# A change to a kernel

A Trainium2 kernel in raw Bass. Each change is traced through the code before it is run; then its result is given, and at the end why.

## The inputs

From the reference program:

~~~python
kernel_name = 'mk_macaron_d1_jaxref_r8_90f93d'
~~~

The reference program's inputs, by name, type and shape:

~~~text
L0_attn_input_sequence: float32 [4, 1024, 128]
L0_attn_Wk: float32 [128, 128]
L0_attn_bk: float32 [128]
L0_attn_gk: float32 [128]
L0_attn_betak: float32 [128]
L0_attn_Wq: float32 [128, 128]
L0_attn_bq: float32 [128]
L0_attn_gq: float32 [128]
L0_attn_betaq: float32 [128]
L0_attn_Wv: float32 [128, 128]
L0_attn_bv: float32 [128]
L0_attn_gv: float32 [128]
L0_attn_betav: float32 [128]
L0_ffn_wqkv: float32 [2, 128, 1536]
L0_ffn_q_scale: float32 [2, 64]
L0_ffn_k_scale: float32 [2, 64]
L0_ffn_wo: float32 [2, 512, 128]
L0_ffn_ln_g: float32 [2, 128]
L0_ffn_ln_b: float32 [2, 128]
L0_ffn_w1: float32 [2, 128, 682]
L0_ffn_b1: float32 [2, 682]
L0_ffn_w2: float32 [2, 341, 128]
L0_ffn_b2: float32 [2, 128]
~~~

## The kernel

This version passes the check below. Parts that the changes do not touch are left out, as marked.

~~~python
from contextlib import ExitStack
import numpy as np
import concourse.bass as bass
from concourse import mybir
ALU = mybir.AluOpType
ACT = mybir.ActivationFunctionType
AX = mybir.AxisListType.X
F32 = mybir.dt.float32
BF16 = mybir.dt.bfloat16
F32R = mybir.dt.float32r
P = 128
DIM = 128
HEADS = 8
DH = 64
WIN = 64
INNER = HEADS * DH
HID = DIM * 4 * 2 // 3
DEPTH = 2
SEQS = 4
SLEN = 1024
TILES = SLEN // P
ITERS = DEPTH * SEQS
NT = ITERS * TILES
PAIRS = HEADS // 2
CH = [(0, 128), (128, 128), (256, HID - 256)]
EPS = 1e-5
QK_SCALE = float(DH) ** 0.5
HALF = TILES // 2
# ... lines 29 to 31 left out
KQV, LN_OUT, LN_IN = 0, 3 * TILES, 4 * TILES
SLOTS = 5 * TILES
class Tile:
    def __init__(self, c, stack):
        self.c = c
        self.i = c % TILES
        self.first = stack * NT
    def count(self, back=0, every=1, unit=1):
        return ((self.c - back + self.first) // every + 1) * unit
    def loads(self):
        return self.c // TILES // SEQS + (self.first // NT * DEPTH + 1)
# ... lines 43 to 49 stand in the diff
            return Tile(c, stack) if 0 <= c < NT else None
        return f
    def burst_of(g):
        if (g - BURST) % TILES or g < BURST:
            return None
# ... lines 55 to 60 stand in the diff
    rope_d = nc.dram_tensor("rope_d", [DEPTH, P, TILES, 2, 2, DH], F32, kind="Internal").ap()
    qkv_d = nc.dram_tensor("qkv_d", [DEPTH, P, 2, 3 * INNER], F32, kind="Internal").ap()
    w1_d = nc.dram_tensor("w1_d", [DEPTH, P, 2, 2 * HID], F32, kind="Internal").ap()
    mid = nc.dram_tensor("mid", [SEQS, SLEN, DIM], F32, kind="Internal").ap()
    with ExitStack() as ctx:
        def sb(name, shape, dt=F32):
            return ctx.enter_context(nc.sbuf_tensor(name, shape, dt))
        def ps(name, cols):
            return ctx.enter_context(nc.psum_tensor(name, [P, cols], F32))
        def sem(name):
            return ctx.enter_context(nc.semaphore(name))
        def sems(name, n):
            return [sem(f"{name}{k}") for k in range(n)]
# ... lines 74 to 77 left out
        zeros = sb("zeros", [P, DIM])
        mhalf = sb("mhalf", [P, HEADS])
        epsilon = sb("epsilon", [P, HEADS])
# ... lines 81 to 92 left out
        w_kqv = sb("w_kqv", [P, 3, DIM])
        b_kqv = sb("b_kqv", [P, 3 * DIM])
        kq_gb = sb("kq_gb", [P, 4])
        v_gb = sb("v_gb", [P, 2, DIM])
        x_att = sb("x_att", [P, TILES, DIM])
        x_mid = sb("x_mid", [P, TILES, DIM])
        x_b2 = sb("x_b2", [P, TILES, DIM])
        x_new = sb("x_new", [P, TILES, DIM])
        h = sb("h", [P, 4, DIM])
        hT = sb("hT", [P, 2, 2, P])
        sq = sb("sq", [P, 2 * INNER])
# ... lines 104 to 107 left out
        rope_c = sb("rope_c", [P, 2 * INNER])
        rope_s = sb("rope_s", [P, 2 * INNER])
        q_r = sb("q_r", [P, 2, INNER])
        k_a = sb("k_a", [P, INNER])
        k_r = sb("k_r", [P, 2, INNER])
        qT = sb("qT", [P, 2, PAIRS, P])
        kT = sb("kT", [P, PAIRS, 4, WIN])
# ... lines 115 to 117 left out
        shift = sb("shift", [P, 2, HEADS])
        probs = sb("probs", [P, 2, HEADS, P])
        rsums = sb("rsums", [P, 2, HEADS])
        pT = sb("pT", [P, HEADS, P])
# ... lines 122 to 128 left out
        h2n = sb("h2n", [P, 2, DIM])
        h2T = sb("h2T", [P, 2, SLEN])
        gelu = sb("gelu", [P, 2, HALF * P])
# ... lines 132 to 144 stand in the diff
        QK = ps("QK", 1024)
        VB = ps("VB", 512)
        SC = ps("SC", 1024)
        TO = ps("TO", 1536)
        TT, OB = TO[:, 0:1024], TO[:, 1024:1536]
        s_w = sem("s_w")
        s_zero = sem("s_zero")
# ... lines 152 to 161 left out
        s_rope = sems("s_rope", TILES)
# ... lines 163 to 200 left out
        s_h2 = sems("s_h2", 4)
# ... lines 202 to 212 left out
        s_w2 = sem("s_w2")
        s_xn = sem("s_xn")
# ... lines 215 to 247 stand in the diff
        half_step = (x_att, x_mid, x_b2, sq)
        y_in = gelu[:].rearrange("p a (t c) -> p (a t) c", c=DIM)
        rope_raw = probs[:].rearrange("p b h k -> p (b h k)")
        staged = act2[:].rearrange("p a b c -> p (a b c)")
# ... lines 252 to 256 left out
        rope_of = [(rope[:, 0:HALF].rearrange("p t a b d -> p t (a b d)"),
                    rope[:, HALF:TILES].rearrange("p t a b d -> p t (a b d)")),
                   tuple(buf[:].rearrange("p (t m) -> p t m", m=4 * DH) for buf in (rope_c, rope_s))]
        qkv_of = [(w_qkv[:, 0, :], w_qkv[:, 1, :]),
                  (own_cols[:, third:2 * third], prev_cols[:, 2 * INNER + third:2 * INNER + 2 * third])]
# ... lines 262 to 267 stand in the diff
            for k, (a, b) in enumerate(((0, 0), (0, 1), (1, 0))):
                last = mm(dst, fr(left(a)), fr(right(b)), start=(k == 0), stop=(k == 2))
            return last
        def flat(buf):
            return buf[:].rearrange("p t c -> p (t c)") if len(buf.shape) == 3 else buf[:]
        def tokens(buf):
            return buf[:] if len(buf.shape) == 3 else buf[:].rearrange("p (t c) -> p t c", t=TILES)
        def banks(k):
            src = TT if k % 2 == 0 else QK
# ... lines 277 to 282 left out
        def rows(ap):
            return ap.rearrange("(t p) c -> p t c", p=P)
# ... lines 285 to 287 left out
        def _(sp):
# ... lines 289 to 329 left out
            def moves(tile):
# ... lines 331 to 335 left out
                if t := tile(WO):
                    i, k = t.i, t.i % 4
                    need(sp, s_xm, t.count())
                    sp.dma_start(h2[:, k, 0:64], x_mid[:, i, 0:64]).then_inc(s_h2[k], 16)
                    sp.dma_start(h2[1:128, k, 64:128], x_mid[0:127, i, 64:128]).then_inc(s_h2[k], 16)
                    before = x_mid[127:128, i - 1, 64:128] if i else zeros[0:1, 0:64]
                    sp.dma_start(h2[0:1, k, 64:128], before).then_inc(s_h2[k], 16)
            def store(l, s, n):
                for half in range(2):
                    need(sp, s_xn, n * 2 + (half + 1))
                    a, b = half * HALF, (half + 1) * HALF
                    sp.dma_start(rows(stream[l + 1, s, 1 + a * P:1 + b * P, :]), x_new[:, a:b, :]).then_inc(s_st, 16)
            def stack(k):
                first = k * ITERS
                def iteration(n, at=(), after_burst=None):
                    l, s = divmod(n, SEQS)
                    for j in range(TILES):
                        def tile(skew):
                            c = n * TILES + j - skew
# ... lines 355 to 360 stand in the diff
                                do()
                        moves(tile)
                        if j == BURST - TILES and n:
                            lb, sb_ = divmod(n - 1, SEQS)
                            store(lb, sb_, n - 1 + first)
                            if after_burst:
                                after_burst()
                def wait_tile(s_, n, unit=1):
                    need(sp, s_, (n + k * NT + 1) * unit)
                if k == 0:
                    load_wo(0)
                    for s in range(SEQS):
                        sp.wait_ge(g_y, s + 1)
                        sp.dma_start(rows(stream[0, s, 1:, :]), arrived[s][:]).then_inc(g_sto, 16)
                    sp.wait_ge(s_lo, 4)
                    store_tables(1)
                    sp.wait_ge(s_w, N_CONST)
                    sp.wait_ge(s_b1, 1)
# ... lines 379 to 385 stand in the diff
                    sp.wait_ge(s_ffnw, 96 - 15)
                    store_tables(0)
                for n in range(1, SEQS - 1):
                    iteration(n)
# ... lines 390 to 403 left out
                iteration(SEQS, [(0, rope_after(5)), (1, rope_after(6)), (2, after_qkv), (2, rope_after(7)), (6, after_wo)],
                          lambda: load_ffn(1))
                for n in range(SEQS + 1, ITERS):
                    iteration(n)
                for g in range(NT, LAST + 1):
                    moves(lambda skew: Tile(g - skew, k) if 0 <= g - skew < NT else None)
                store(1, SEQS - 1, first + ITERS - 1)
# ... lines 411 to 447 stand in the diff
            def transpose(dst, src):
                return nc.tensor.transpose(dst, src, ident[:])
            pe.wait_ge(s_w, N_CONST)
            pe.wait_ge(s_cast, 2)
            for l in range(DEPTH):
                for g in range(2):
                    for c, (at, n) in enumerate(CH):
# ... lines 455 to 459 left out
            def probs_transposed(t, half):
                pe.wait_ge(s_p, t.count(unit=2) + (half - 1))
# ... lines 462 to 485 left out
            def step(stack):
# ... lines 487 to 572 left out
            def ffn(tile, n):
                last_in = tile(FFN_IN)
                pe.wait_ge(s_ffnw, last_in.loads() * 96 - 15)
                def w1_pair(k):
                    half, c = divmod(k, 3)
                    at, m = CH[c]
# ... lines 579 to 586 left out
                    for dst, col in ((g, HID + at), (a, at)):
                        product(mm, dst[0:m], lambda x: w_1[:, x, col:col + m],
                                lambda x: h2T[:, x, half * 512:half * 512 + 512]).then_inc(s_w1, 1)
                def w2_half(half):
                    dst = VB if half == 0 else OB
                    pe.wait_ge(s_act2, n * 6 + (3 * half + 3))
# ... lines 593 to 597 left out
                    for q in range(HALF):
                        for c, (at, m) in enumerate(CH):
                            last = mm(dst[:, q * DIM:q * DIM + DIM], act2[0:m, half, c, q * P:q * P + P],
# ... lines 601 to 603 left out
                    w1_pair(k)
                w2_half(0)
# ... lines 606 to 659 stand in the diff
            v = nc.vector
            v.memset(zeros[:], 0.0).then_inc(s_zero, 1)
            v.memset(v_prev[:, 0, :], 0.0).then_inc(s_zero, 1)
# ... lines 663 to 677 stand in the diff
                    last = v.tensor_scalar(dst[:, k, :], src[:, k, :], mv_g[:, m, 0:1], rs_g[:, m:m + 1],
                                           ALU.subtract, ALU.mult)
                return last
            dve.wait_ge(s_zero, ZEROED)
            for s in range(SEQS):
                dve.wait_ge(g_in[s], 16)
# ... lines 684 to 691 stand in the diff
            dve.wait_ge(s_w, N_CONST)
            v.tensor_copy(ident_b[:], ident[:]).then_inc(s_cast, 1)
            v.tensor_copy(mask_b[:], mask_f[:]).then_inc(s_cast, 1)
            def rotation(l, i, n):
                at = i % HALF
                return v.tensor_tensor(rope_of[l][i // HALF][:, at:at + n], rope_raw.rearrange("p (t m) -> p t m", t=TILES)[:, i:i + n],
                                       gains[:, l].rearrange("p a b d -> p (a b d)").unsqueeze(1).to_broadcast([P, n, 4 * DH]),
                                       ALU.mult)
            for l in (1, 0):
                if l:
                    for i in (0, HALF):
                        rotation(l, i, HALF).then_inc(s_lo, 1)
# ... lines 704 to 720 left out
            def highest(t, half):
                dve.wait_ge(s_s, t.count())
                v.tensor_reduce(top[:, t.i % 2, 4 * half:4 * half + 4],
                                SC[:, half * 512:half * 512 + 512].rearrange("q (h k) -> q h k", h=4),
                                AX, ALU.max).then_inc(s_mx, 1)
            def shifted(t, half):
                hd = slice(4 * half, 4 * half + 4)
                dve.wait_ge(s_mx, t.count(unit=2) + (half - 1))
                v.scalar_tensor_tensor(out=shift[:, t.i % 2, hd], in0=top[:, t.i % 2, hd], scalar=-1.0,
                                       in1=qgain[:, t.i % 2, :].rearrange("p (c e) -> p e c", e=2)[:, half], op0=ALU.mult, op1=ALU.mult).then_inc(s_sh, 1)
            def clipped(t):
# ... lines 732 to 734 left out
                need(dve, s_qg, t.count(back=2))
                v.tensor_scalar(clip2[:, b, 0:8], norm2[:, b, 0:8], 1e-24, QK_SCALE ** -2,
                                ALU.max, ALU.mult).then_inc(s_cl, 1)
            def step(tile, burst, before):
                if before is not None:
# ... lines 740 to 745 stand in the diff
                        v.tensor_tensor(x_new[:, half * HALF:half * HALF + HALF, :], src,
                                        x_b2[:, half * HALF:half * HALF + HALF, :], ALU.add).then_inc(s_xn, 1)
# ... lines 748 to 753 left out
                if t := tile(WO):
# ... lines 755 to 758 left out
                    v.tensor_tensor(x_mid[:, i, :], OB[:, 0:DIM], x_att[:, i, :], ALU.add).then_inc(s_xm, 1)
# ... lines 760 to 762 left out
                if t := tile(QKV):
# ... lines 764 to 767 left out
                    for m, signal in ((0, s_q), (1, s_k)):
                        dve.wait_ge(signal, t.count())
                        src = qk(QK[:, :])[:, m]
# ... lines 771 to 806 left out
                if t := tile(TH):
# ... lines 808 to 812 left out
                    v.tensor_tensor(fr(hT[:, b, 1, :]), VB[:, 0:P], hT[:, b, 0, :], ALU.subtract).then_inc(s_hl, 1)
                if t := tile(FFN_IN):
                    dve.wait_ge(s_h2T, t.count())
                    own = slice(t.i * P, t.i * P + P)
                    v.tensor_tensor(fr(h2T[:, 1, own]), VB[:, P:2 * P], h2T[:, 0, own], ALU.subtract).then_inc(s_h2l, 1)
                if burst is not None:
                    n = burst
                    for k in range(6):
                        half, c = divmod(k, 3)
# ... lines 822 to 824 left out
                        v.scalar_tensor_tensor(out=act2[0:m, half, c, :], in0=banks(k)[0][0:m], scalar=b_1[0:m, c:c + 1],
                                               in1=gelu[0:m, k % 2, :], op0=ALU.add, op1=ALU.mult).then_inc(s_act2, 1)
            dve.wait_ge(s_tab, 6 * 16)
            dve.wait_ge(s_qkvw, 1)
# ... lines 829 to 899 stand in the diff
                v.scalar_tensor_tensor(out=flat(kept[s]), in0=flat(half_step[s]), scalar=0.5, in1=flat(kept[s]),
                                       op0=ALU.mult, op1=ALU.add).then_inc(g_x2, 1)
        @block.scalar
        def _(act):
            def copy(dst, src):
                return nc.scalar.activation(dst, src, ACT.Copy)
            def exponentials(t, half):
                b = t.i % 2
                act.wait_ge(s_sh, t.count(unit=2) + (half - 1))
                for hd in range(4 * half, 4 * half + 4):
                    last = nc.scalar.activation(probs[:, b, hd, :], SC[:, hd * P:hd * P + P], ACT.Exp,
                                                bias=shift[:, b, hd:hd + 1], scale=qgain[:, b, hd % 4 * 2 + half:hd % 4 * 2 + half + 1])
                last.then_inc(s_p, 1)
            def step(tile, burst, before):
# ... lines 914 to 952 left out
                if t := tile(ATT):
                    act.wait_ge(s_to, t.count())
                    need(act, s_y, t.count(back=1))
                    copy(oT[:], OB[:].rearrange("d (c t) -> d c t", c=PAIRS)).then_inc(s_oT, 1)
                if burst is not None:
                    n = burst
                    for k in range(6):
# ... lines 960 to 964 left out
                        nc.scalar.activation(gelu[0:m, k % 2, :], banks(k)[1][0:m], ACT.Gelu,
                                             bias=b_1[0:m, 3 + c:4 + c]).then_inc(s_gelu, 1)
            act.wait_ge(s_w, N_CONST)
            for l in (1, 0):
                copy(fr(qkv_of[l][0]), qkv_raw[l]).then_inc(s_hi, 1)
                act.wait_ge(s_fold, 1)
                copy(fr(w1_of[l][0]), w_1ln[:, l, :]).then_inc(s_hi, 1)
            act.wait_ge(s_tab, 6 * 16)
            act.wait_ge(s_zero, ZEROED)
# ... lines 974 to 1004 stand in the diff
            pool.wait_ge(s_zero, ZEROED)
            def rstd(slot, lot):
                own = slice(slot, slot + TILES)
                pool.wait_ge(g_mv, lot)
                g.tensor_tensor(ve_g[:, own], mv_g[:, own, 1], epsilon[:, 0:TILES], ALU.add).then_inc(g_ve, 1)
                pool.wait_ge(g_ve, lot)
                g.tensor_tensor(rs_g[:, own], ve_g[:, own], mhalf[:, 0:TILES], ALU.pow).then_inc(g_rs, 1)
# ... lines 1012 to 1017 left out
            def step(tile, burst, before):
                if t := tile(FFN_IN):
                    i, b = t.i, t.i % 2
                    need(pool, s_mv2, t.count())
                    g.tensor_tensor(ve2[:, b, :], mv2[:, b, 1:2], epsilon[:, 0:1], ALU.add).then_inc(s_ve2, 1)
# ... lines 1023 to 1030 left out
                if t := tile(QKV + 1):
                    b = t.i % 2
                    pool.wait_ge(s_cl, t.count(unit=2) - 1)
                    g.tensor_tensor(rnorm[:, b, :], clip2[:, b, 8:16], mhalf[:, 0:8], ALU.pow).then_inc(s_rn, 1)
# ... lines 1035 to 1037 left out
                    g.tensor_tensor(k_r[:, b, :].rearrange("p (h d) -> p h d", h=HEADS),
                                    k_a[:].rearrange("p (h d) -> p h d", h=HEADS),
                                    rnorm[:, b, :].unsqueeze(2).to_broadcast([P, HEADS, DH]), ALU.mult).then_inc(s_kr, 1)
                    pool.wait_ge(s_cl, t.count(unit=2))
                    need(pool, s_p, t.count(back=2, unit=2))
                    g.tensor_tensor(qgain[:, b, :], clip2[:, b, 0:8], mhalf[:, 0:8], ALU.pow).then_inc(s_qg, 1)
                if t := tile(QKV):
                    b = t.i % 2
                    pool.wait_ge(s_rot, t.count())
                    need(pool, s_tqk, t.count(back=2, unit=2))
                    g.tensor_tensor(q_r[:, b, :], rope_c[:, 0:512], rope_s[:, 0:512], ALU.add).then_inc(s_qr, 1)
                    need(pool, s_kr, t.count(back=1))
# ... lines 1050 to 1071 stand in the diff
    half_idx = np.arange(0, DH, 2, dtype=f)
    inv_freq = (f(1.0) / np.power(f(10000.0), half_idx / f(DH))).astype(f)
# ... lines 1074 to 1077 left out
    scale = np.power(base[None, :], power[:, None]).astype(f)
# ... lines 1079 to 1087 left out
    own, prev = (c <= r), (c >= r)
# ... lines 1089 to 1094 left out
    return (np.ascontiguousarray(rope), np.ascontiguousarray(mask), np.eye(P, dtype=f))
# ... lines 1096 to 1124 left out
~~~

## The check

Each version is built for the chip and then run in the instruction-level simulator with its race detector on. The run must end, and the outputs must be finite and agree with the reference within bounds. A version can fail by a data race, a semaphore race, a deadlock, NaN or inf, wrong values, a read of memory that it has not written, or a refusal by the build. The simulator fills memory that was never written with NaN and refuses most reads of bytes that still belong to an earlier tile. The race detector takes semaphore waits and drains, with what follows from them, as order. Queue order serves between TensorE's matmuls and transposes, except in the row-tile case below; on another engine it does not order a compute instruction's write after an earlier compute instruction's read, whatever the distance. It also counts as data races, when nothing orders them, two engines on one PSUM bank and 32-partition quadrant, reads included; two matmuls from different row tiles of one tiling mode into one bank and quadrant; and two Pool instructions in which different Q7 cores both read or both write the same 16 partitions, the cores being counted from each operand's start partition. A wait on an engine's compute instruction covers its earlier compute instructions. Most reads of SBUF or PSUM bytes last written under another tensor's name are refused, padding included.

## Change 1, to the kernel above

~~~diff
--- before.py
+++ after.py
@@ -43,7 +43,7 @@
 def need(eng, sem, count):
     if count > 0:
         eng.wait_ge(sem, count)
-def pipeline(step, stack):
+def pipeline(step, stack, after_two=None):
     def tile_of(g):
         def f(skew):
             c = g - skew
@@ -55,6 +55,15 @@
         return (g - BURST) // TILES + stack * ITERS
     for g in range(LAST + 2):
         step(tile_of(g), burst_of(g), burst_of(g - 1))
+        if g == 1 and after_two:
+            after_two()
+AHEAD = TILES + 1
+ROWS = SEQS * TILES
+def row(g):
+    return (g, *divmod(g, TILES)) if 0 <= g < ROWS else None
+def prepared(g, j):
+    s, r = divmod(g + AHEAD - j, TILES)
+    return s if r == 0 and 0 <= s < SEQS else None
 def build(nc, x_in, w_attn, b_attn, kq_gain, v_gain, wqkv, qk_gain, wo_in, ln_gb, w1_in, b1_in, w2_in,
           b2_in, rope_in, mask_in, ident_in, out):
     stream = nc.dram_tensor("stream", [DEPTH + 1, SEQS, SLEN + 1, DIM], F32, kind="Internal").ap()
@@ -132,13 +141,16 @@
         act2 = sb("act2", [P, 2, 3, HALF * P])
         v_g = sb("v_g", [P, TILES, DIM])
         x_2 = sb("x_2", [P, TILES, DIM])
+        x_2b = sb("x_2b", [P, TILES, DIM])
         pT2 = sb("pT2", [P, TILES, P])
         st_g = sb("st_g", [P, SLOTS, 6])
         mv_g = sb("mv_g", [P, SLOTS, 2])
         ve_g = sb("ve_g", [P, SLOTS])
         rs_g = sb("rs_g", [P, SLOTS])
+        mn_g = sb("mn_g", [P, SLOTS])
+        nb_g = sb("nb_g", [P, SLOTS])
+        minus = sb("minus", [P, TILES])
         fence = sb("fence", [P, 1])
-        mx_g = sb("mx_g", [P, 2])
         nm_g = sb("nm_g", [P, 2])
         sm_g = sb("sm_g", [P, 2])
         rl_g = sb("rl_g", [P, 2])
@@ -215,33 +227,48 @@
         s_st = sem("s_st")
         g_in = sems("g_in", SEQS)
         g_fin = sems("g_fin", SEQS)
-        g_ld = sem("g_ld")
-        g_x1 = sem("g_x1")
         g_st = sem("g_st")
         g_mv = sem("g_mv")
         g_ve = sem("g_ve")
         g_rs = sem("g_rs")
         g_y = sem("g_y")
+        g_sto = sem("g_sto")
+        g_ld = sem("g_ld")
+        g_x1 = sem("g_x1")
+        g_sti = sem("g_sti")
+        g_mvi = sem("g_mvi")
+        g_rsi = sem("g_rsi")
+        g_nbi = sem("g_nbi")
+        g_yn = sem("g_yn")
         g_xy = sem("g_xy")
         g_ty = sem("g_ty")
         g_yT = sem("g_yT")
         g_pr = sem("g_pr")
         g_z = sem("g_z")
+        g_stk = sem("g_stk")
+        g_mvk = sem("g_mvk")
+        g_rsk = sem("g_rsk")
+        g_nbk = sem("g_nbk")
         g_zn = sem("g_zn")
-        g_vg = sem("g_vg")
         g_tk = sem("g_tk")
         g_kT = sem("g_kT")
+        g_vg = sem("g_vg")
         g_s = sem("g_s")
-        g_mx = sem("g_mx")
         g_nm = sem("g_nm")
         g_p = sem("g_p")
         g_tp = sem("g_tp")
-        g_pTv = sem("g_pTv")
-        g_pTa = sem("g_pTa")
+        g_pT = sem("g_pT")
         g_o = sem("g_o")
         g_rl = sem("g_rl")
         g_x2 = sem("g_x2")
-        g_sto = sem("g_sto")
+        g_sto2 = sem("g_sto2")
+        g_mvo = sem("g_mvo")
+        g_rso = sem("g_rso")
+        g_nbo = sem("g_nbo")
+        g_on = sem("g_on")
+        g_mid = sems("g_mid", SEQS)
+        g_new = sems("g_new", SEQS)
+        g_out = sem("g_out")
         block = ctx.enter_context(nc.Block())
         arrived = (x_att, x_mid, x_b2, x_2)
         kept = (v_g, x_2, pT2, pT)
@@ -262,6 +289,11 @@
         w1_of = [(w_1[:, 0, :], w_1[:, 1, :]),
                  tuple(buf[:].rearrange("p b n -> p (b n)")[:, 0:2 * HID] for buf in (q_r, k_r))]
         y_T = q_r[:].rearrange("p b n -> p (b n)")
+        z = act2[:].rearrange("p a b c -> p (a b c)").rearrange("p (i m) -> p i m", i=TILES)
+        k_T = (rope_c[:], kT[:].rearrange("d c s k -> d (c s k)"))
+        q_T = (rope_s[:], sq[:])
+        v_n = (v_g[:], qT[:].rearrange("p b c t -> p (b c t)").rearrange("p (t c) -> p t c", c=DIM))
+        x_o = (x_2, x_2b)
         def fr(ap):
             return ap.bitcast(F32R)
         def product(mm, dst, left, right):
@@ -355,6 +387,8 @@
                             return Tile(c, k) if 0 <= c < NT else None
                         if j == 0 and l > 0:
                             need(sp, s_st, (first - 1 + n) * 32 + 16)
+                        if j == 0 and l == 0 and k == 1:
+                            sp.wait_ge(g_new[s], 16)
                         loads(tile(0), l, s)
                         for when, do in at:
                             if when == j:
@@ -379,7 +413,13 @@
                     load_ffn(0, whole=False)
                     sp.wait_ge(g_sto, 16 * SEQS)
                     sp.wait_ge(s_st, 16)
-                iteration(0)
+                def last_of_attention():
+                    attention_stores(SEQS - 1)
+                    sp.wait_ge(g_o, ROWS)
+                    for s in range(SEQS - 1):
+                        sp.wait_ge(g_mid[s], 16)
+                        sp.dma_start(tokens(kept[s]), rows(mid[s])).then_inc(g_fin[s], 16)
+                iteration(0, [(2, last_of_attention)] if k else ())
                 if k == 0:
                     sp.wait_ge(s_rope[TILES - 1], 1)
                     sp.wait_ge(s_qkvw, 1)
@@ -411,37 +451,34 @@
             stack(0)
             stack_done(sp, 0)
             def attention_loads(s):
+                need(sp, g_x1, s)
                 sp.dma_start(x_att[:], rows(x_in[s])).then_inc(g_ld, 16)
                 sp.dma_start(x_b2[:], rows(stream[DEPTH, s, 1:, :])).then_inc(g_ld, 16)
-            def attention(s, more):
-                if more:
-                    sp.wait_ge(g_x1, s + 1)
-                    attention_loads(s + 1)
+            def attention_stores(s):
                 sp.wait_ge(g_x2, (s + 1) * TILES)
-                sp.dma_start(rows(mid[s]), x_2[:]).then_inc(g_sto, 16)
-                sp.wait_ge(g_y, s * 2 + (SEQS + 2))
-                sp.dma_start(rows(stream[0, s, 1:, :]), x_new[:]).then_inc(g_sto, 16)
+                sp.dma_start(rows(mid[s]), x_o[s % 2][:]).then_inc(g_mid[s], 16)
+                sp.wait_ge(g_on, s + 1)
+                sp.dma_start(rows(stream[0, s, 1:, :]), x_new[:]).then_inc(g_new[s], 16)
             attention_loads(0)
             load_qkv(0)
             load_wo(0)
             for i in range(TILES):
                 load_rope(0, i)
             load_ffn(0)
-            with sp.Fori(0, SEQS - 1) as s:
-                attention(s, True)
-            attention(SEQS - 1, False)
-            sp.wait_ge(g_sto, SEQS * 3 * 16)
+            for s in range(1, SEQS):
+                attention_loads(s)
             for s in range(SEQS - 1):
-                sp.dma_start(tokens(kept[s]), rows(mid[s])).then_inc(g_fin[s], 16)
+                attention_stores(s)
+            sp.wait_ge(g_x1, SEQS)
             stack(1)
             stack_done(sp, 1)
             sp.dma_start(tokens(kept[SEQS - 1]), rows(mid[SEQS - 1])).then_inc(g_fin[SEQS - 1], 16)
             for s in range(SEQS):
                 sp.dma_start(tokens(half_step[s]), rows(stream[DEPTH, s, 1:, :])).then_inc(g_fin[s], 16)
             for s in range(SEQS):
-                sp.wait_ge(g_x2, SEQS * TILES + s + 1)
-                sp.dma_start(rows(out[s]), tokens(kept[s])).then_inc(g_sto, 16)
-            sp.wait_ge(g_sto, SEQS * 4 * 16)
+                sp.wait_ge(g_x2, ROWS + s + 1)
+                sp.dma_start(rows(out[s]), tokens(kept[s])).then_inc(g_out, 16)
+            sp.wait_ge(g_out, SEQS * 16)
         @block.tensor
         def _(pe):
             mm = nc.tensor.matmul
@@ -606,54 +643,90 @@
                 w2_half(1)
             pipeline(step(0), 0)
             stack_done(pe, 0)
-            with pe.Fori(0, SEQS) as s:
-                pe.wait_ge(g_y, s * 2 + (SEQS + 1))
-                for i in range(TILES):
-                    last = transpose(TT[:, i * P:i * P + P], y_in[:, i, :])
+            def projected(s, i):
+                if i == 0:
+                    pe.wait_ge(g_yT, s * 2 + 2)
+                else:
+                    pe.wait_ge(g_z, s * TILES + i)
+                mm(VB[:, 0:384], y_T[:, i * P:i * P + P],
+                   w_kqv[:, :, :].rearrange("p a b -> p (a b)"), start=True, stop=True).then_inc(g_pr, 1)
+            def y_turned(s, half):
+                if half == 0:
+                    pe.wait_ge(g_yn, s + 1)
+                    need(pe, g_kT, s * 4)
+                else:
+                    pe.wait_ge(g_yT, s * 2 + 1)
+                for i in range(HALF):
+                    last = transpose(VB[:, i * P:i * P + P], y_in[:, half * HALF + i, :])
                 last.then_inc(g_ty, 1)
-                pe.wait_ge(g_yT, s + 1)
-                for i in range(TILES):
-                    if i >= 2:
-                        pe.wait_ge(g_z, s * TILES + (i - 1))
-                    mm(QK[:, i % 2 * 512:i % 2 * 512 + 384], y_T[:, i * P:i * P + P],
-                       w_kqv[:, :, :].rearrange("p a b -> p (a b)"), start=True, stop=True).then_inc(g_pr, 1)
-                zn = act2[:].rearrange("p a b c -> p (a b c)").rearrange("p (i m) -> p i m", i=TILES)
-                for m, dst in ((0, TT), (1, SC)):
+            def z_turned(s, m, half):
+                n = 2 * m + half
+                if half == 0:
                     pe.wait_ge(g_zn, s * 3 + (m + 1))
-                    for i in range(TILES):
-                        last = transpose(dst[:, i * P:i * P + P], zn[:, i, m * DIM:m * DIM + DIM])
-                    last.then_inc(g_tk, 1)
-                pe.wait_ge(g_kT, s * 2 + 2)
-                for i in range(TILES + 2):
-                    if i < TILES:
-                        dst = QK if i % 2 else SC
-                        if i >= 2:
-                            pe.wait_ge(g_p, s * TILES + (i - 1))
-                        for m in range(2):
-                            last = mm(dst[:, m * 512:m * 512 + 512], rope_c[:, i * P:i * P + P],
-                                      rope_s[:, m * 512:m * 512 + 512], start=True, stop=True)
-                        last.then_inc(g_s, 1)
-                    if 0 <= (k := i - 1) < TILES:
-                        pe.wait_ge(g_p, s * TILES + (k + 1))
-                        if k:
-                            pe.wait_ge(g_pTv, s * TILES + k)
-                            pe.wait_ge(g_pTa, s * TILES + k)
-                        for m in range(TILES):
-                            last = transpose(TT[:, m * P:m * P + P], probs[:, k % 2, m, :])
-                        last.then_inc(g_tp, 1)
-                    if 0 <= (k := i - 2):
-                        pe.wait_ge(g_pTv, s * TILES + (k + 1))
-                        pe.wait_ge(g_pTa, s * TILES + (k + 1))
-                        if k >= 2:
-                            pe.wait_ge(g_x2, s * TILES + (k - 1))
-                        if k == 0:
-                            pe.wait_ge(g_vg, s * 2 + 2)
-                        dst = OB if k % 2 else VB
-                        src = pT2 if k % 2 else pT
-                        for m in range(TILES):
-                            last = mm(dst[:, 0:DIM], src[:, m, :], v_g[:, m, :], start=(m == 0), stop=(m == TILES - 1))
-                        last.then_inc(g_o, 1)
-                pe.wait_ge(g_x2, s * TILES + TILES)
+                if n:
+                    pe.wait_ge(g_kT, s * 4 + n)
+                else:
+                    pe.wait_ge(g_z, s * TILES + TILES)
+                for i in range(HALF):
+                    last = transpose(VB[:, i * P:i * P + P], z[:, half * HALF + i, m * DIM:m * DIM + DIM])
+                last.then_inc(g_tk, 1)
+            for g in range(-AHEAD, ROWS + 2):
+                if t := row(g):
+                    g, s, i = t
+                    dst = QK if g % 2 else SC
+                    if i == 0:
+                        pe.wait_ge(g_kT, s * 4 + 4)
+                    need(pe, g_p, g - 1)
+                    for m in range(2):
+                        last = mm(dst[:, m * 512:m * 512 + 512], k_T[s % 2][:, i * P:i * P + P],
+                                  q_T[s % 2][:, m * 512:m * 512 + 512], start=True, stop=True)
+                    last.then_inc(g_s, 1)
+                if (s := prepared(g, 2)) is not None:
+                    y_turned(s, 1)
+                if (s := prepared(g, 3)) is not None:
+                    projected(s, 1)
+                if (s := prepared(g, 4)) is not None:
+                    projected(s, 4)
+                if (s := prepared(g, 5)) is not None:
+                    projected(s, 7)
+                if (s := prepared(g, 7)) is not None:
+                    z_turned(s, 0, 1)
+                if (s := prepared(g, 8)) is not None:
+                    z_turned(s, 1, 1)
+                if t := row(g - 1):
+                    k, s, i = t
+                    pe.wait_ge(g_p, k + 1)
+                    need(pe, g_pT, k)
+                    for m in range(TILES):
+                        last = transpose(TT[:, m * P:m * P + P], probs[:, k % 2, m, :])
+                    last.then_inc(g_tp, 1)
+                if (s := prepared(g, 3)) is not None:
+                    projected(s, 2)
+                if (s := prepared(g, 4)) is not None:
+                    projected(s, 5)
+                if t := row(g - 2):
+                    k, s, i = t
+                    pe.wait_ge(g_pT, k + 1)
+                    need(pe, g_x2, k)
+                    if i == 0:
+                        pe.wait_ge(g_vg, s * 2 + 2)
+                    src = pT2 if k % 2 else pT
+                    for m in range(TILES):
+                        last = mm(OB[:, 0:DIM], src[:, m, :], v_n[s % 2][:, m, :], start=(m == 0), stop=(m == TILES - 1))
+                    last.then_inc(g_o, 1)
+                if (s := prepared(g, 1)) is not None:
+                    y_turned(s, 0)
+                if (s := prepared(g, 2)) is not None:
+                    projected(s, 0)
+                if (s := prepared(g, 3)) is not None:
+                    projected(s, 3)
+                if (s := prepared(g, 4)) is not None:
+                    projected(s, 6)
+                if (s := prepared(g, 6)) is not None:
+                    z_turned(s, 0, 0)
+                if (s := prepared(g, 7)) is not None:
+                    z_turned(s, 1, 0)
+            pe.wait_ge(g_x2, ROWS)
             pipeline(step(1), 1)
         @block.vector
         def _(dve):
@@ -663,15 +736,16 @@
             v.memset(b_1all[:], 0.0).then_inc(s_zero, 1)
             v.memset(mhalf[:], -0.5).then_inc(s_zero, 1)
             v.memset(epsilon[:], EPS).then_inc(s_zero, 1)
+            v.memset(minus[:], -1.0).then_inc(s_zero, 1)
             def stats(tile, slot):
                 return v.bn_stats(st_g[:, slot, :], tile)
-            def stats_fence(n):
-                dve.wait_ge(g_st, n * 2 - 1)
-                v.tensor_copy(fence[:], zeros[:, 0:1]).then_inc(g_st, 1)
-            def aggregate(n, slot):
-                for k in range(slot, slot + n):
+            def stats_fence(signal, n):
+                dve.wait_ge(signal, n * 2 - 1)
+                v.tensor_copy(fence[:], zeros[:, 0:1]).then_inc(signal, 1)
+            def aggregate(slot):
+                for k in range(slot, slot + TILES):
                     last = v.bn_aggr(mv_g[:, k, :], st_g[:, k, :])
-                last.then_inc(g_mv, 1)
+                return last
             def normalise(dst, src, slot):
                 for k in range(TILES):
                     m = slot + k
@@ -684,8 +758,8 @@
                 for k in range(TILES):
                     last = stats(arrived[s][:, k, :], s * TILES + k)
                 last.then_inc(g_st, 1)
-                stats_fence(s + 1)
-                aggregate(TILES, s * TILES)
+                stats_fence(g_st, s + 1)
+                aggregate(s * TILES).then_inc(g_mv, 1)
             for s in range(SEQS):
                 dve.wait_ge(g_rs, s + 1)
                 normalise(arrived[s], arrived[s], s * TILES).then_inc(g_y, 1)
@@ -740,6 +814,8 @@
                     for half in range(2):
                         dve.wait_ge(s_w2, before * 2 + (half + 1))
                         if half == 0:
+                            if before == ITERS:
+                                dve.wait_ge(g_new[SEQS - 1], 16)
                             dve.wait_ge(s_xb2, tile(FFN_IN + 1).count())
                             dve.wait_ge(s_st, before * 32 + 16)
                         src = (VB if half == 0 else OB)[:, :].rearrange("p (t c) -> p t c", t=HALF)
@@ -829,71 +905,85 @@
             v.memset(v_own[:, :, :].rearrange("p t (h d) -> p (t h) d", d=DH + 1)[:, :, DH:DH + 1], 1.0).then_inc(s_vone, 1)
             pipeline(step, 0)
             stack_done(dve, 0)
-            with dve.Fori(0, SEQS) as s:
-                lot, rs = s * 3 + SEQS, s * 5 + SEQS
-                dve.wait_ge(g_ld, s * 32 + 32)
-                v.scalar_tensor_tensor(out=flat(x_mid), in0=flat(x_b2), scalar=0.5, in1=flat(x_att),
-                                       op0=ALU.mult, op1=ALU.add).then_inc(g_x1, 1)
-                dve.wait_ge(g_x1, s + 1)
-                for k in range(TILES):
-                    last = stats(x_mid[:, k, :], LN_IN + k)
-                last.then_inc(g_st, 1)
-                stats_fence(lot + 1)
-                aggregate(TILES, LN_IN)
-                dve.wait_ge(g_rs, rs + 1)
-                normalise(y_in, x_mid, LN_IN).then_inc(g_y, 1)
-                z = act2[:].rearrange("p a b c -> p (a b c)").rearrange("p (i m) -> p i m", i=TILES)
-                for i in range(TILES + 1):
-                    if i < TILES:
-                        dve.wait_ge(g_pr, s * TILES + (i + 1))
-                        v.tensor_tensor(z[:, i, :], QK[:, i % 2 * 512:i % 2 * 512 + 384], b_kqv[:], ALU.add).then_inc(g_z, 1)
-                    if i:
-                        dve.wait_ge(g_z, s * TILES + i)
-                        for m in range(3):
-                            last = stats(z[:, i - 1, m * DIM:m * DIM + DIM], KQV + m * TILES + i - 1)
-                last.then_inc(g_st, 1)
-                stats_fence(lot + 2)
+            def shifted_in(s, i):
+                dve.wait_ge(g_pr, s * TILES + (i + 1))
+                if i == 0:
+                    need(dve, g_tk, s * 4)
+                    need(dve, g_vg, s * 2 - 1)
+                v.tensor_tensor(z[:, i, :], VB[:, 0:384], b_kqv[:], ALU.add).then_inc(g_z, 1)
+            def z_stats(s, i):
+                dve.wait_ge(g_z, s * TILES + (i + 1))
                 for m in range(3):
-                    aggregate(TILES, KQV + m * TILES)
-                for m in range(3):
-                    dve.wait_ge(g_rs, rs + (m + 2))
-                    zz = z[:, :, m * DIM:m * DIM + DIM]
-                    normalise(zz, zz, KQV + m * TILES).then_inc(g_zn, 1)
-                dve.wait_ge(g_sto, (s * 2 + SEQS) * 16)
-                for i in range(TILES + 2):
-                    if i < TILES:
-                        b = i % 2
-                        dve.wait_ge(g_s, s * TILES + (i + 1))
-                        v.tensor_reduce(mx_g[:, b:b + 1], (QK if b else SC)[:, :], AX, ALU.max).then_inc(g_mx, 1)
-                        dve.wait_ge(g_mx, s * TILES + (i + 1))
-                        v.tensor_scalar(nm_g[:, b:b + 1], mx_g[:, b:b + 1], -1.0, None, ALU.mult).then_inc(g_nm, 1)
-                    if 0 <= (k := i - 1) < TILES:
-                        b = k % 2
-                        dve.wait_ge(g_tp, s * TILES + (k + 1))
-                        if k >= 2:
-                            dve.wait_ge(g_o, s * TILES + (k - 1))
-                        v.tensor_copy((pT2 if b else pT)[:, 0:4, :],
-                                      TT[:, 0:512].rearrange("k (h q) -> k h q", h=4)).then_inc(g_pTv, 1)
-                        if k >= 2:
-                            dve.wait_ge(g_x2, s * TILES + (k - 1))
-                        v.reciprocal(rl_g[:, b:b + 1], sm_g[:, b:b + 1]).then_inc(g_rl, 1)
-                    if 0 <= (k := i - 2):
-                        b = k % 2
-                        dve.wait_ge(g_rl, s * TILES + (k + 1))
-                        dve.wait_ge(g_o, s * TILES + (k + 1))
-                        if k == 0:
-                            dve.wait_ge(g_xy, s + 1)
-                        v.scalar_tensor_tensor(out=x_2[:, k, :], in0=(OB if b else VB)[:, 0:DIM], scalar=rl_g[:, b:b + 1],
-                                               in1=sq[:, k * DIM:k * DIM + DIM], op0=ALU.mult, op1=ALU.add).then_inc(g_x2, 1)
-                        if k:
-                            dve.wait_ge(g_x2, s * TILES + k)
-                            stats(x_2[:, k - 1, :], LN_OUT + k - 1)
-                dve.wait_ge(g_x2, s * TILES + TILES)
-                stats(x_2[:, TILES - 1, :], LN_OUT + TILES - 1).then_inc(g_st, 1)
-                stats_fence(lot + 3)
-                aggregate(TILES, LN_OUT)
-                dve.wait_ge(g_rs, rs + 5)
-                normalise(x_new, x_2, LN_OUT).then_inc(g_y, 1)
+                    last = stats(z[:, i, m * DIM:m * DIM + DIM], KQV + m * TILES + i)
+                if i == TILES - 1:
+                    last.then_inc(g_stk, 1)
+            for g in range(-AHEAD, ROWS + 3):
+                if (s := prepared(g, 2)) is not None:
+                    pass
+                if (s := prepared(g, 3)) is not None:
+                    shifted_in(s, 0)
+                    shifted_in(s, 1)
+                    z_stats(s, 0)
+                if (s := prepared(g, 4)) is not None:
+                    shifted_in(s, 3)
+                    shifted_in(s, 4)
+                    z_stats(s, 3)
+                if (s := prepared(g, 5)) is not None:
+                    shifted_in(s, 6)
+                    shifted_in(s, 7)
+                    z_stats(s, 6)
+                    z_stats(s, 7)
+                    stats_fence(g_stk, s + 1)
+                    for m in range(3):
+                        need(dve, g_nbk, s * 3)
+                        aggregate(KQV + m * TILES).then_inc(g_mvk, 1)
+                if t := row(g):
+                    g, s, i = t
+                    b = g % 2
+                    dve.wait_ge(g_s, g + 1)
+                    v.tensor_reduce(nm_g[:, b:b + 1], (QK if b else SC)[:, :], AX, ALU.max, negate=True).then_inc(g_nm, 1)
+                if (s := prepared(g, 3)) is not None:
+                    shifted_in(s, 2)
+                    z_stats(s, 1)
+                    z_stats(s, 2)
+                if (s := prepared(g, 4)) is not None:
+                    shifted_in(s, 5)
+                    z_stats(s, 4)
+                    z_stats(s, 5)
+                if t := row(g - 1):
+                    k, s, i = t
+                    b = k % 2
+                    dve.wait_ge(g_p, k + 1)
+                    need(dve, g_x2, k - 1)
+                    v.reciprocal(rl_g[:, b:b + 1], sm_g[:, b:b + 1]).then_inc(g_rl, 1)
+                if (s := prepared(g, 0)) is not None:
+                    dve.wait_ge(g_ld, s * 32 + 32)
+                    need(dve, g_xy, s)
+                    v.scalar_tensor_tensor(out=flat(x_mid), in0=flat(x_b2), scalar=0.5, in1=flat(x_att),
+                                           op0=ALU.mult, op1=ALU.add).then_inc(g_x1, 1)
+                    dve.wait_ge(g_x1, s + 1)
+                    for k in range(TILES):
+                        last = stats(x_mid[:, k, :], LN_IN + k)
+                    last.then_inc(g_sti, 1)
+                    stats_fence(g_sti, s + 1)
+                    need(dve, g_nbi, s)
+                    aggregate(LN_IN).then_inc(g_mvi, 1)
+                if t := row(g - 2):
+                    k, s, i = t
+                    b = k % 2
+                    dve.wait_ge(g_rl, k + 1)
+                    dve.wait_ge(g_o, k + 1)
+                    if i == 0:
+                        dve.wait_ge(g_xy, s + 1)
+                    v.scalar_tensor_tensor(out=x_o[s % 2][:, i, :], in0=OB[:, 0:DIM], scalar=rl_g[:, b:b + 1],
+                                           in1=x_o[s % 2][:, i, :], op0=ALU.mult, op1=ALU.add).then_inc(g_x2, 1)
+                    dve.wait_ge(g_x2, k + 1)
+                    last = stats(x_o[s % 2][:, i, :], LN_OUT + i)
+                    if i == TILES - 1:
+                        last.then_inc(g_sto2, 1)
+                        stats_fence(g_sto2, s + 1)
+                        need(dve, g_nbo, s)
+                        aggregate(LN_OUT).then_inc(g_mvo, 1)
             pipeline(step, 1)
             for s in range(SEQS):
                 dve.wait_ge(g_fin[s], 32)
@@ -974,31 +1064,68 @@
             act.wait_ge(s_vone, 1)
             pipeline(step, 0)
             stack_done(act, 0)
-            with act.Fori(0, SEQS) as s:
-                act.wait_ge(g_ty, s + 1)
-                copy(y_T, TT[:]).then_inc(g_yT, 1)
-                for m, src, dst in ((0, TT, rope_c), (1, SC, rope_s)):
-                    act.wait_ge(g_tk, s * 2 + (m + 1))
-                    nc.scalar.activation(dst[:], src[:], ACT.Identity, bias=kq_gb[:, 2 * m + 1:2 * m + 2],
-                                         scale=kq_gb[:, 2 * m:2 * m + 1]).then_inc(g_kT, 1)
-                for i in range(TILES + 1):
-                    if i < TILES:
-                        b = i % 2
-                        act.wait_ge(g_nm, s * TILES + (i + 1))
-                        if i >= 2:
-                            act.wait_ge(g_tp, s * TILES + (i - 1))
-                            act.wait_ge(g_rl, s * TILES + (i - 1))
-                        nc.scalar.activation(probs[:, b].rearrange("p a b -> p (a b)"), (QK if b else SC)[:], ACT.Exp,
-                                             bias=nm_g[:, b:b + 1], accum_out=sm_g[:, b:b + 1]).then_inc(g_p, 1)
-                    if i:
-                        k = i - 1
-                        b = k % 2
-                        act.wait_ge(g_tp, s * TILES + (k + 1))
-                        if k >= 2:
-                            act.wait_ge(g_o, s * TILES + (k - 1))
-                        copy((pT2 if b else pT)[:, 4:8, :],
-                             TT[:, 512:1024].rearrange("k (h q) -> k h q", h=4)).then_inc(g_pTa, 1)
-            pipeline(step, 1)
+            def normalise(dst, src, slot):
+                for k in range(TILES):
+                    n = slot + k
+                    last = nc.scalar.activation(dst[:, k, :], src[:, k, :], ACT.Identity,
+                                                bias=nb_g[:, n:n + 1], scale=rs_g[:, n:n + 1])
+                return last
+            def y_moved(s, half):
+                act.wait_ge(g_ty, s * 2 + (half + 1))
+                if half == 0:
+                    need(act, g_pr, s * TILES)
+                copy(y_T[:, half * 512:half * 512 + 512], VB[:]).then_inc(g_yT, 1)
+            def z_moved(s, m, half):
+                act.wait_ge(g_tk, s * 4 + (2 * m + half + 1))
+                nc.scalar.activation((q_T if m else k_T)[s % 2][:, half * 512:half * 512 + 512], VB[:], ACT.Identity,
+                                     bias=kq_gb[:, 2 * m + 1:2 * m + 2], scale=kq_gb[:, 2 * m:2 * m + 1]).then_inc(g_kT, 1)
+            def z_normalised(s, m):
+                act.wait_ge(g_nbk, s * 3 + (m + 1))
+                zz = z[:, :, m * DIM:m * DIM + DIM]
+                normalise(zz, zz, KQV + m * TILES).then_inc(g_zn, 1)
+            def out_normalised(s):
+                act.wait_ge(g_nbo, s + 1)
+                if s:
+                    act.wait_ge(g_new[s - 1], 16)
+                normalise(x_new, x_o[s % 2], LN_OUT).then_inc(g_on, 1)
+            for g in range(-AHEAD, ROWS + 1):
+                if (s := prepared(g, 2)) is not None:
+                    y_moved(s, 0)
+                    y_moved(s, 1)
+                if (s := prepared(g, 6)) is not None:
+                    z_normalised(s, 0)
+                if (s := prepared(g, 7)) is not None:
+                    z_moved(s, 0, 0)
+                if (s := prepared(g, 8)) is not None:
+                    z_moved(s, 1, 0)
+                    z_moved(s, 1, 1)
+                if t := row(g):
+                    g, s, i = t
+                    b = g % 2
+                    act.wait_ge(g_nm, g + 1)
+                    need(act, g_tp, g - 1)
+                    need(act, g_rl, g - 1)
+                    nc.scalar.activation(probs[:, b].rearrange("p a b -> p (a b)"), (QK if b else SC)[:], ACT.Exp,
+                                         bias=nm_g[:, b:b + 1], accum_out=sm_g[:, b:b + 1]).then_inc(g_p, 1)
+                if (s := prepared(g, 7)) is not None:
+                    z_moved(s, 0, 1)
+                if t := row(g - 1):
+                    k, s, i = t
+                    act.wait_ge(g_tp, k + 1)
+                    need(act, g_o, k - 1)
+                    copy((pT2 if k % 2 else pT)[:], TT[:].rearrange("k (h q) -> k h q", h=TILES)).then_inc(g_pT, 1)
+                if (s := prepared(g, 1)) is not None:
+                    act.wait_ge(g_nbi, s + 1)
+                    need(act, g_ty, s * 2)
+                    need(act, g_xy, s)
+                    normalise(y_in, x_mid, LN_IN).then_inc(g_yn, 1)
+                if (s := prepared(g, 6)) is not None:
+                    z_normalised(s, 1)
+                if (s := prepared(g, 8)) is not None:
+                    z_normalised(s, 2)
+                if (t := row(g - 5)) and t[2] == TILES - 1:
+                    out_normalised(t[1])
+            pipeline(step, 1, lambda: out_normalised(SEQS - 1))
         @block.gpsimd
         def _(pool):
             g = nc.gpsimd
@@ -1050,22 +1177,44 @@
                     g.tensor_tensor(k_a[:], rope_c[:, 512:1024], rope_s[:, 512:1024], ALU.add).then_inc(s_ka, 1)
             pipeline(step, 0)
             stack_done(pool, 0)
-            with pool.Fori(0, SEQS) as s:
-                rstd(LN_IN, s * 5 + (SEQS + 1))
-                pool.wait_ge(g_y, s * 2 + (SEQS + 1))
-                g.tensor_tensor(sq[:], flat(x_mid), gelu[:].rearrange("p a b -> p (a b)"), ALU.add).then_inc(g_xy, 1)
-                for m in range(3):
-                    rstd(KQV + m * TILES, s * 5 + (SEQS + 2 + m))
-                pool.wait_ge(g_zn, s * 3 + 3)
-                z = act2[:].rearrange("p a b c -> p (a b c)").rearrange("p (i m) -> p i m", i=TILES)
-                vz = z[:, :, 2 * DIM:3 * DIM]
-                scaled = k_r[:].rearrange("p a (t c) -> p (a t) c", c=DIM)
-                g.tensor_tensor(scaled, vz, v_gb[:, 0:1, :].to_broadcast([P, TILES, DIM]), ALU.mult).then_inc(g_vg, 1)
-                pool.wait_ge(g_vg, s * 2 + 1)
-                g.tensor_tensor(v_g[:], scaled, v_gb[:, 1:2, :].to_broadcast([P, TILES, DIM]), ALU.add).then_inc(g_vg, 1)
-                rstd(LN_OUT, s * 5 + (SEQS + 5))
+            def rstd_and_shift(slot, n, moments, inverse, shift):
+                own = slice(slot, slot + TILES)
+                pool.wait_ge(moments, n)
+                g_ = nc.gpsimd
+                g_.tensor_tensor(ve_g[:, own], mv_g[:, own, 1], epsilon[:, 0:TILES], ALU.add)
+                g_.tensor_tensor(mn_g[:, own], mv_g[:, own, 0], minus[:], ALU.mult).then_inc(inverse, 1)
+                pool.wait_ge(inverse, 2 * n - 1)
+                g_.tensor_tensor(rs_g[:, own], ve_g[:, own], mhalf[:, 0:TILES], ALU.pow).then_inc(inverse, 1)
+                pool.wait_ge(inverse, 2 * n)
+                g_.tensor_tensor(nb_g[:, own], mn_g[:, own], rs_g[:, own], ALU.mult).then_inc(shift, 1)
+            for at in range(-AHEAD, ROWS + 3):
+                if (s := prepared(at, 0)) is not None:
+                    need(pool, g_yn, s)
+                    rstd_and_shift(LN_IN, s + 1, g_mvi, g_rsi, g_nbi)
+                if (t := row(at - 3)) and t[2] == TILES - 1:
+                    need(pool, g_on, t[1])
+                    rstd_and_shift(LN_OUT, t[1] + 1, g_mvo, g_rso, g_nbo)
+                if (s := prepared(at, 5)) is not None:
+                    need(pool, g_zn, s * 3)
+                    for m in range(3):
+                        rstd_and_shift(KQV + m * TILES, s * 3 + m + 1, g_mvk, g_rsk, g_nbk)
+                if (s := prepared(at, 7)) is not None:
+                    pool.wait_ge(g_yn, s + 1)
+                    if s >= 2:
+                        pool.wait_ge(g_on, s - 1)
+                        pool.wait_ge(g_mid[s - 2], 16)
+                    g.tensor_tensor(flat(x_o[s % 2]), flat(x_mid), gelu[:].rearrange("p a b -> p (a b)"), ALU.add).then_inc(g_xy, 1)
+                if (s := prepared(at, 8)) is not None:
+                    pool.wait_ge(g_zn, s * 3 + 3)
+                    if s >= 2:
+                        pool.wait_ge(g_o, (s - 1) * TILES)
+                    vz = z[:, :, 2 * DIM:3 * DIM]
+                    scaled = k_r[:].rearrange("p a (t c) -> p (a t) c", c=DIM)
+                    g.tensor_tensor(scaled, vz, v_gb[:, 0:1, :].to_broadcast([P, TILES, DIM]), ALU.mult).then_inc(g_vg, 1)
+                    pool.wait_ge(g_vg, s * 2 + 1)
+                    g.tensor_tensor(v_n[s % 2], scaled, v_gb[:, 1:2, :].to_broadcast([P, TILES, DIM]), ALU.add).then_inc(g_vg, 1)
             pipeline(step, 1)
-ZEROED = 5
+ZEROED = 6
 N_CONST = 16 * 16
 def tables():
     f = np.float32
~~~

### Trace

1. The diff in order.
- `pipeline` gains `after_two`, called after step g==1. `row` and `prepared` schedule 32 rows and the preparation of each sequence.
- Buffers: adds x_2b, mn_g, nb_g and minus; drops mx_g.
- Semaphores: g_sto is split into g_mid[4], g_new[4] and g_out; statistics, z and output semaphores are added.
- Aliases: `k_T`=(rope_c, kT), `q_T`=(rope_s, sq), `v_n`=(v_g, qT), `x_o`=(x_2, x_2b).
- SP: waits g_new[s] in iterations of stack 1, adds `last_of_attention` at j=2 of iteration 0, and unrolls loads and stores.
- PE, DVE, ACT and Pool: the Fori bodies become software pipelines; preparation uses VB only, PV uses OB, P transposes use TT, scores use SC/QK.
- ZEROED becomes 6.

2. ZEROED. The memsets are zeros, v_prev, b_1all, mhalf, epsilon and minus, which makes six. The constant agrees.

3. Schedule. `prepared(g, j)` fires for s at g = 8s-9+j. For s=0, j=0 is g=-9 and j=8 is g=-1; scores start at g=0. For s=3, j=0 is g=15 and j=8 is g=23; the last row is 31.

4. Is VB reused too early? For s=0: `y_turned(0,0)` waits g_yn 1; ACT copies to g_yT 1; `y_turned(0,1)` waits g_yT 1; `projected(0,0)` waits g_yT 2; `projected(0,i)` waits g_z i, which is DVE's read of the previous projection. `z_turned(0,0,0)` waits g_z 8, and the later three wait g_kT 1, 2, 3. `y_turned(1,0)` waits g_kT 4. Each write follows the last read of the bank, so VB is a chain. PE and a reader never share it unordered.

5. Scores and PV. Score g waits g_p g-1, which is the exponential of g-2, the last reader of that buffer. DVE's maximum also precedes it through g_nm. TT: the transposes of k wait g_pT k. OB: PV of k waits g_x2 k. pT/pT2: the copy of k waits g_o k-1, the PV of k-2. probs waits g_tp g-1. sm_g waits g_rl g-1, and rl_g waits g_x2 k-1. For g=17 the value of each g-1 wait is 16, which clears row 15 of the same parity.

6. Preparation buffers. y_in is written after g_ty 2s and g_xy s. x_mid is rewritten after g_xy s. y_T waits g_pr 8s. z is rewritten after g_tk 4s and g_vg 2s-1, the reads of all three parts. v_n for s=2 waits g_o 8. k_T for s=2 is written at g=14 or 15, by when ACT has seen g_nm past row 7, hence those scores finished. These accesses are ordered.

7. Statistics. For LN_IN, Pool waits g_yn s before it rewrites rs_g and nb_g; ACT's normalise had waited g_nbi, so the earlier read of mn_g is also finished. LN_OUT uses g_on and KQV uses g_zn the same way. Inside `rstd_and_shift` the first add has no increment, but the wait for 2n-1 on the next Pool instruction covers it. All operands start at partition 0, so the Q7 cores map alike. DVE's st_g rewrites follow waits on later DVE instructions, which cover the old bn_aggr.

8. Can the waits form a cycle? SP issues loads 1, 2, 3 first, needing g_x1 up to 3, reached at g=7. Only then does it store sequence 0. Pool needs g_on 1 and g_mid[0] at g=14, and the output normalise of s=0 runs at ACT's g=12. ACT needs g_new[0] at g=20 and g_new[1] at g=28. For s=3, row(g-5) would need g=36, outside the ACT loop, and `after_two` supplies it. SP waits for it at j=2, after loads of tiles 0, 1 and 2, so ACT's steps 0 and 1 can be fed. Nothing printed closes a cycle.

9. x_new. ACT rewrites it for s after g_new[s-1]. DVE's first burst of stack 1 waits g_new[3], which follows the others through g_on and ACT's waits. Closed.

10. x_o. Sequences 0 and 2 write x_2, and 1 and 3 write x_2b. Before s=2, Pool waits `g_on` 1 and `g_mid[0]`; before s=3, g_on 2 and g_mid[1]. The last uses of x_2 are the DMA `sp.dma_start(rows(mid[s]), x_o[s % 2][:])` with s=2, signalling g_mid[2], and ACT's normalise of s=2, signalling g_on 3.

11. Who next writes x_2? `kept = (v_g, x_2, pT2, pT)`, so kept[1] is x_2. In `last_of_attention` SP runs: `attention_stores(3)`; wait g_o 32; wait g_mid[0] 16 and load v_g; wait g_mid[1] 16 and load x_2 from mid[1]; wait g_mid[2] 16 and load pT2. The write into x_2 is issued before the wait for g_mid[2]. Is the store that reads x_2 for mid[2] already ordered by something else?

12. Test of the other paths. g_x2 32 is a DVE count, g_o 32 a PE count, g_on 4 an ACT count. ACT did wait g_new[2] before the s=3 output, and that DMA was issued after the mid[2] one, but its increment belongs to another DMA. Pool's only g_mid waits are for 0 and 1. stack(1) waits g_new[0] before its loads, nothing for g_mid[2]. The Trainium skill's DMA page states that completion is not FIFO per issuing engine and that the completion semaphore is the order an author has. It does say that a later descriptor on the same engine and queue finds the earlier one's read finished, but that is queue order, not a semaphore wait or a drain. The read of x_2 and its overwrite therefore have no semaphore path. The removed line `sp.wait_ge(g_sto, SEQS * 3 * 16)` used to cover all such stores.

13. The sibling cases. kept[0]=v_g is last read by PV of s=2, covered by g_o. kept[2]=pT2 is covered by g_o too. kept[3]=pT comes after the second stack, with g_mid[3] not waited in the printed lines; its DRAM read of mid[3] follows `stack_done(sp, 1)`, whose body is left out. That place is a second, weaker suspicion of the same kind.

14. Space grows by about 4.3 KiB per partition; the total cannot be formed from the printed lines. Operands: tensor_reduce with `negate` reads PSUM once on DVE, Pool touches only SBUF. Values follow the same formulas, with nb = -mean * rstd.

15. Weighing. The fault met on every schedule is the unordered pair on x_2: the store of mid[2] reads it and the load of kept[1] overwrites it without a wait for g_mid[2]. The forecast is a data race.

Verdict before the run: it fails with a data race (chance of passing: 10 in 100).

### Result

The version passed the check. It also gave the right result on a Trainium2 chip.

## Why change 1 passed

A near version deadlocked:

~~~text
DeadlockException: Deadlock detected!
simulate(): machine quiescent with 18 timeline(s) still parked — deadlock:
  core 0 I-19717: parked on SemWait { wait: SyncWait { sync_type: semaphore, id: 222, ant_name: Some("g_s"), wait_mode: sem_ge_imm, wait_value: Some(15), wait_reg: None }, receive_overhead_ns: 7 }
  core 0 I-26059: parked on SemWait { wait: SyncWait { sync_type: semaphore, id: 233, ant_name: Some("g_nbo"), wait_mode: sem_ge_imm, wait_value: Some(1), wait_reg: None }, receive_overhead_ns: 8 }
[cut]
~~~

From that version to this one:

~~~diff
--- before.py
+++ after.py
@@ -1192,10 +1192,4 @@
                     need(pool, g_yn, s)
                     rstd_and_shift(LN_IN, s + 1, g_mvi, g_rsi, g_nbi)
-                if (s := prepared(at, 2)) is not None:
-                    pool.wait_ge(g_yn, s + 1)
-                    if s >= 2:
-                        pool.wait_ge(g_on, s - 1)
-                        pool.wait_ge(g_mid[s - 2], 16)
-                    g.tensor_tensor(flat(x_o[s % 2]), flat(x_mid), gelu[:].rearrange("p a b -> p (a b)"), ALU.add).then_inc(g_xy, 1)
                 if (t := row(at - 3)) and t[2] == TILES - 1:
                     need(pool, g_on, t[1])
@@ -1205,4 +1199,10 @@
                     for m in range(3):
                         rstd_and_shift(KQV + m * TILES, s * 3 + m + 1, g_mvk, g_rsk, g_nbk)
+                if (s := prepared(at, 7)) is not None:
+                    pool.wait_ge(g_yn, s + 1)
+                    if s >= 2:
+                        pool.wait_ge(g_on, s - 1)
+                        pool.wait_ge(g_mid[s - 2], 16)
+                    g.tensor_tensor(flat(x_o[s % 2]), flat(x_mid), gelu[:].rearrange("p a b -> p (a b)"), ALU.add).then_inc(g_xy, 1)
                 if (s := prepared(at, 8)) is not None:
                     pool.wait_ge(g_zn, s * 3 + 3)
~~~

The place that could most easily have broken is Pool's residual add for s=2, which waits `pool.wait_ge(g_on, s - 1)`, that is g_on 1. ACT gives g_on 1 at g=12, after `act.wait_ge(g_nbo, s + 1)`, and Pool itself supplies g_nbo 1 at at=10, where row(7) ends sequence 0.

The near version put the add under `prepared(at, 2)`, at=9 for s=2. Pool then waited for ACT, and ACT for Pool's at=10. The message shows g_nbo parked at 1. The g_s wait for 15 fits DVE's row 14: PE likely stopped at the end of g=13 in `z_turned(2, 0, 0)`, which needs g_zn 7 from the blocked ACT, so only 14 scores were issued.

`prepared(at, 7)` puts the add at 14 for s=2 and 22 for s=3, after the LN_OUT work at 10 and 18. It still precedes DVE's need of g_xy 3 at g=15. The rule comes from the code: a queue must not wait for a result that depends on its own later instruction.

The suspected x_2 overwrite is ordered too. ACT waits g_new[2] before g_on 4, and SP waits g_on 4 before the reload. By the DMA page, a semaphore increment lands after every earlier write of its SDMA engine, and both stores span 128 partitions, so the mid[2] store had finished reading.

The trace in hindsight. The forecast was wrong. Step 12 named the deciding path, "ACT did wait g_new[2] before the s=3 output", then dismissed it because "its increment belongs to another DMA". It assumed, without checking, that a later store's semaphore says nothing of an earlier store. The printed order in `attention_stores` (mid[s], then new[s]), equal 128-partition shapes and the strongly ordered increment show otherwise. The page's "not FIFO" warning concerns a later DMA on fewer engines. That the checker credits this same path is likely, since the pass names no pair.

Step 13's second suspicion is absent from the passing version: SP waits g_new[3] in stack 1 before it loads mid[3], and the same rule covers g_mid[3].

Step 6 put k_T for s=2 at "g=14 or 15"; both halves are written at g=14, and q_T at 15. Step 8 compared Pool's g=14 with ACT's g=12 but omitted the g_nbo link at at=10, the one that the near version broke.

To carry over. When a DMA's own semaphore is not waited on, check whether a wait on a later DMA of the same queue using the same SDMA engines covers it. When one queue's stages are reordered in a software pipeline, follow each wait back through other engines to that queue's own later instructions.
